# A change to a kernel

A Trainium2 kernel in Tile for eight cores. Each change is traced through the code before it is run; then its result is given, and at the end why.

## The inputs

From the reference program:

~~~python
kernel_name = 'mk_decoder_postln_d1_seqx_r2_5411ae'
~~~

The reference program's inputs, by name, type and shape, before any split over the cores:

~~~text
x: bfloat16 [8, 512, 512]
ctx_768: bfloat16 [8, 512, 384]
L0_attn_ln_gamma: bfloat16 [512]
L0_attn_ln_beta: bfloat16 [512]
L0_attn_w_qkv: bfloat16 [512, 3072]
L0_attn_w_out: bfloat16 [1024, 512]
L0_attn_log_temp: bfloat16 [1]
L0_xattn_Wq: bfloat16 [512, 512]
L0_xattn_bq: bfloat16 [512]
L0_xattn_Wk: bfloat16 [384, 512]
L0_xattn_bk: bfloat16 [512]
L0_xattn_Wv: bfloat16 [384, 512]
L0_xattn_bv: bfloat16 [512]
L0_xattn_Wo: bfloat16 [512, 512]
L0_xattn_bo: bfloat16 [512]
L0_ffn_W_fc: bfloat16 [2048, 512]
L0_ffn_b_fc: bfloat16 [2048]
L0_ffn_A_fc: bfloat16 [16, 512]
L0_ffn_B_fc: bfloat16 [2048, 16]
L0_ffn_W_proj: bfloat16 [512, 2048]
L0_ffn_b_proj: bfloat16 [512]
L0_ffn_A_proj: bfloat16 [16, 2048]
L0_ffn_B_proj: bfloat16 [512, 16]
~~~

## The kernel

This version passes the check below.

~~~python
from concourse import mybir
import concourse.bass as bass
from concourse.masks import make_identity
F32 = mybir.dt.float32
BF = mybir.dt.bfloat16
F16 = mybir.dt.float16
I32 = mybir.dt.int32
A = mybir.AluOpType
AF = mybir.ActivationFunctionType
AX = mybir.AxisListType
RG = [list(range(8))]
NCORE = ("core_a", "core_b", "hbm")
OFF = 1536.0
POTC = float.fromhex("0x1.fffffcp+0") / 127.0
def input_shard_spec():
    return {
        "x": (NCORE, None, None),
        "ctx_768": (NCORE, None, None),
        "L0_ffn_W_fc": (NCORE, None),
        "L0_ffn_B_fc": (NCORE, None),
        "L0_ffn_W_proj": (None, NCORE),
        "L0_ffn_A_proj": (None, NCORE),
    }
def kernel(tc, ins, outs):
    nc = tc.nc
    V, S, G, PE, SP = nc.vector, nc.scalar, nc.gpsimd, nc.tensor, nc.sync
    out = outs[0]
    import contextlib
    with contextlib.ExitStack() as es:
        P = es.enter_context(tc.sbuf_pool(name="const", bufs=1))
        W = es.enter_context(tc.sbuf_pool(name="work", bufs=2))
        psA = es.enter_context(tc.psum_pool(name="psA", bufs=2))
        psB = es.enter_context(tc.psum_pool(name="psB", bufs=4))
        def pa(dt=F32, shape=(128, 2, 512)):
            return psA.tile(list(shape), dt, name="pa", tag="pa")
        def pb(dt=F32, shape=(128, 512)):
            return psB.tile(list(shape), dt, name="pb", tag="pb")
        def const(shape, dt, name):
            return P.tile(shape, dt, name=name)
        xs = const([128, 4, 512], BF, "xs")
        SP.dma_start(out=xs[:], in_=ins["x"][0].rearrange("(t p) d -> p t d", p=128))
        gbr = const([8, 128], BF, "gbr")
        S.dma_start(out=gbr[0:4, :], in_=ins["L0_attn_ln_gamma"].rearrange("(k p) -> k p", p=128))
        S.dma_start(out=gbr[4:8, :], in_=ins["L0_attn_ln_beta"].rearrange("(k p) -> k p", p=128))
        lt = const([128, 1], BF, "lt")
        S.dma_start(out=lt[:], in_=ins["L0_attn_log_temp"][:].partition_broadcast(128))
        AR = es.enter_context(tc.tile_pool(name="arena", bufs=1))
        def at(kb, shape, dt, name):
            return AR.tile(shape, dt, name=name, offset=int(kb * 1024))
        wqkv = at(0, [128, 4, 3072], BF, "wqkv")
        wv_ = ins["L0_attn_w_qkv"].rearrange("(k p) n -> p k n", p=128)
        pid = SP.partition_id()
        wsl = at(116, [128, 4, 384], BF, "wsl")
        SP.dma_start(out=wsl[:], in_=wv_[:, :, bass.ds(pid * 384, 384)])
        for c in range(3):
            SP.dma_start(out=wqkv[:, :, c * 1024:(c + 1) * 1024], in_=wv_[:, :, c * 1024:(c + 1) * 1024])
        wosl = at(119, [128, 512], BF, "wosl")
        SP.dma_start(out=wosl[:], in_=ins["L0_attn_w_out"][bass.ds(pid * 128, 128), :])
        wfc = const([128, 2, 512], BF, "wfc")
        SP.dma_start(out=wfc[:], in_=ins["L0_ffn_W_fc"].rearrange("(t p) i -> p t i", p=128))
        wpj = const([128, 4, 256], BF, "wpj")
        SP.dma_start(out=wpj[:], in_=ins["L0_ffn_W_proj"].rearrange("(t p) f -> p t f", p=128))
        raw = [at(24 + 16 * i, [128, 8, 512], F32, f"raw{i}") for i in range(3)]
        ctx = const([128, 4, 384], BF, "ctx")
        SP.dma_start(out=ctx[:], in_=ins["ctx_768"][0].rearrange("(t p) d -> p t d", p=128))
        Wk = const([128, 3, 512], BF, "Wk")
        Wv = const([128, 3, 512], BF, "Wv")
        Wq = const([128, 4, 512], BF, "Wq")
        Wo = const([128, 4, 512], BF, "Wo")
        for t, n in ((Wk, "Wk"), (Wv, "Wv"), (Wq, "Wq"), (Wo, "Wo")):
            SP.dma_start(out=t[:], in_=ins["L0_xattn_" + n].rearrange("(k p) n -> p k n", p=128))
        afc = const([16, 512], BF, "afc")
        SP.dma_start(out=afc[:], in_=ins["L0_ffn_A_fc"][:])
        apj = const([16, 256], BF, "apj")
        SP.dma_start(out=apj[:], in_=ins["L0_ffn_A_proj"][:])
        bfc = const([128, 2, 16], BF, "bfc")
        SP.dma_start(out=bfc[:], in_=ins["L0_ffn_B_fc"].rearrange("(t p) r -> p t r", p=128))
        bpj = const([128, 4, 16], BF, "bpj")
        SP.dma_start(out=bpj[:], in_=ins["L0_ffn_B_proj"].rearrange("(t p) r -> p t r", p=128))
        wout = at(64, [128, 8, 512], BF, "wout")
        def colvec(name, nt, tag):
            t = const([128, nt], BF, tag)
            with nc.allow_non_contiguous_dma(reason="small bias vectors"):
                G.dma_start(out=t[:], in_=ins[name].rearrange("(t p) -> p t", p=128))
            f = const([128, nt], F32, tag + "f")
            G.tensor_copy(f[:], t[:])
            return f, t
        bqf, _ = colvec("L0_xattn_bq", 4, "bq")
        bkf, _ = colvec("L0_xattn_bk", 4, "bk")
        _, bvb = colvec("L0_xattn_bv", 4, "bv")
        bfcf, _ = colvec("L0_ffn_b_fc", 16, "bfcv")
        bob = const([128, 512], BF, "bob")
        bpb = const([128, 512], BF, "bpb")
        G.dma_start(out=bob[:], in_=ins["L0_xattn_bo"][:].partition_broadcast(128))
        G.dma_start(out=bpb[:], in_=ins["L0_ffn_b_proj"][:].partition_broadcast(128))
        idf = const([128, 128], F32, "idf")
        make_identity(nc, idf[:])
        idb = const([128, 128], BF, "idb")
        idh = const([128, 128], F16, "idh")
        V.tensor_copy(idb[:], idf[:])
        V.tensor_copy(idh[:], idf[:])
        ones = const([128, 128], BF, "ones")
        V.memset(ones[:], 1.0)
        c129 = const([128, 1], BF, "c129")
        V.memset(c129[:], 129.0)
        mhalf = const([128, 4], F32, "mhalf")
        V.memset(mhalf[:], -0.5)
        S.preload_act_table_set("natural_log_exp_and_others")
        def sc(name, n=1):
            return const([128, n], F32, name)
        def pot(dst, src, mul=None):
            if mul is not None:
                V.tensor_scalar(dst, src, mul, 1e-8, A.mult, A.max)
                V.tensor_scalar(dst, dst, POTC, None, A.mult)
            else:
                V.tensor_scalar(dst, src, 1e-8, POTC, A.max, A.mult)
            V.tensor_scalar(dst.bitcast(I32), dst.bitcast(I32), 0x7F800000, None, A.bitwise_and)
        nbar = [0]
        def xpart(src, k, name):
            dst = sc(name, k)
            p = pa(F32, (128, 8, 128)) if k > 4 else pb(F32, (128, 4, 128))
            for i in range(k):
                PE.matmul(p[:, i, :], lhsT=src[:, i:i + 1].to_broadcast([128, 128]), rhs=idf[:], start=True, stop=True)
            V.tensor_reduce(dst[:], p[:, 0:k, :], AX.X, A.max)
            return dst
        def gmax(src, k):
            nbar[0] += 1
            nm = f"gm{nbar[0]}"
            mine = xpart(src, k, nm + "m")
            ev = const([128, 8, k], F32, nm + "e")
            with tc.collective(replica_groups=RG, shared_outs=[ev[:]], sems=1) as cc:
                (recv,) = cc.sems
                cc.remote_dma_broadcast_einops(ev[:], mine[:], remote_sem=recv, repeat="R p f -> S p R f")
                cc.wait_inc(recv, 16, acquire=[ev[:]])
            dst = sc(nm, k)
            V.tensor_reduce(dst[:], ev[:].rearrange("p r k -> p k r"), AX.X, A.max)
            return dst
        junk = const([128, 2048], BF, "junk")
        def absmax(dst, src, eng=None):
            V.tensor_reduce(dst, src, AX.XY if len(src.shape) == 3 else AX.X, A.max, apply_absolute_value=True)
        def posmax(dst, src):
            V.tensor_scalar(junk[:, 0:src.free_size()], src, 1.0, 0.0, A.mult, A.max, accum_out=dst)
        def ln_stats(src, tag, tiles):
            n = len(tiles)
            st = W.tile([128, n, 6], F32, name="st", tag=f"st{n}")
            mv = W.tile([128, n, 2], F32, name="mv", tag=f"mv{n}")
            rs = const([128, n], F32, tag + "rs")
            nb = const([128, n], F32, tag + "nb")
            for i, t in enumerate(tiles):
                V.bn_stats(st[:, i, :], src(t))
                V.bn_aggr(mv[:, i, :], st[:, i, :])
            G.tensor_scalar(rs[:], mv[:, :, 1], 1e-5, None, A.add)
            G.tensor_tensor(rs[:], rs[:], mhalf[:, 0:n], A.pow)
            G.tensor_scalar(nb[:], mv[:, :, 0], -1.0, None, A.mult)
            G.tensor_tensor(nb[:], nb[:], rs[:], A.mult)
            return rs, nb
        pg = pb(BF, (128, 8))
        PE.transpose(pg[:], gbr[:], idb[0:8, 0:8])
        gcol = const([128, 8], F32, "gcol")
        V.tensor_copy(gcol[:], pg[:])
        gm_ = sc("gm_", 2)
        V.tensor_reduce(gm_[:], gcol[:].rearrange("p (a k) -> p a k", a=2), AX.X, A.max, apply_absolute_value=True)
        gmx = xpart(gm_, 2, "gmx")
        gsc = sc("gsc", 2)
        pot(gsc[:], gmx[:])
        V.tensor_scalar(gsc[:], gsc[:], 12582912.0, None, A.mult)
        for i in range(2):
            V.tensor_scalar(gcol[:, 4 * i:4 * i + 4], gcol[:, 4 * i:4 * i + 4], gsc[:, i:i + 1], gsc[:, i:i + 1], A.add, A.subtract)
        xh = at(104, [128, 4, 512], F32, "xh")
        for t in range(4):
            rs, nb = ln_stats(lambda t: xs[:, t, :], f"ln0{t}", [t])
            S.activation(xh[:, t, :], xs[:, t, :], AF.Identity, bias=nb[:], scale=rs[:])
        loc = sc("loc", 2)
        absmax(loc[:, 1:2], wsl[:])
        h = at(96, [128, 4, 512], F32, "h")
        hm = sc("hm", 4)
        for k in range(4):
            p = pb()
            for t in range(4):
                PE.transpose(p[:, t * 128:(t + 1) * 128], xh[:, t, k * 128:(k + 1) * 128], idf[:])
            S.activation(h[:, k, :], p[:], AF.Identity, bias=gcol[:, 4 + k:5 + k], scale=gcol[:, k:k + 1])
            absmax(hm[:, k:k + 1], h[:, k, :])
        V.tensor_reduce(loc[:, 0:1], hm[:], AX.X, A.max)
        g0 = gmax(loc, 2)
        s_hw = sc("s_hw", 2)
        pot(s_hw[:], g0[:, 0:2])
        s_h, s_w = s_hw[:, 0:1], s_hw[:, 1:2]
        i_hw = sc("i_hw", 2)
        V.reciprocal(i_hw[:], s_hw[:])
        i_h = i_hw[:, 0:1]
        bigw = sc("bigw")
        V.tensor_scalar(bigw[:], s_w, 12582912.0, None, A.mult)
        hT = at(112, [128, 4, 512], BF, "hT")
        for k in range(4):
            t16 = W.tile([128, 512], F16, name="h16", tag="t16")
            V.tensor_scalar(t16[:], h[:, k, :], i_h, OFF - 0.5 + 2.0 ** -9, A.mult, A.add)
            V.tensor_scalar(hT[:, k, :], t16[:], OFF, None, A.subtract)
        def transpose4(src, ident, nk, post):
            for k in range(nk):
                p = pb(BF, (128, 512))
                for t in range(4):
                    PE.transpose(p[:, t * 128:(t + 1) * 128], src[:, t, k * 128:(k + 1) * 128], ident[:])
                post(k, p)
        for c in range(6):
            for k in range(4):
                wsl_ = wqkv[:, k, c * 512:(c + 1) * 512]
                (G if c >= 4 else V).tensor_scalar(wsl_, wsl_, bigw[:], bigw[:], A.add, A.subtract)
        rm = sc("rm", 12)
        for i in (0, 1):
            for j in range(0, 8, 2):
                p = pa()
                for u in range(2):
                    c0 = i * 1024 + (j + u) * 128
                    for k in range(4):
                        PE.matmul(p[:, u, :], lhsT=wqkv[:, k, c0:c0 + 128], rhs=hT[:, k, :], start=k == 0, stop=k == 3)
                S.activation(raw[i][:, j:j + 2, :], p[:], AF.Identity)
                absmax(rm[:, i * 4 + j // 2:i * 4 + j // 2 + 1], raw[i][:, j:j + 2, :])
        for t in range(4):
            p = pa()
            for u in range(2):
                c0 = 2048 + u * 512
                for k in range(4):
                    PE.matmul(p[:, u, :], lhsT=hT[:, k, t * 128:(t + 1) * 128], rhs=wqkv[:, k, c0:c0 + 512], start=k == 0, stop=k == 3)
            S.activation(raw[2][:, 2 * t:2 * t + 2, :], p[:], AF.Identity)
            absmax(rm[:, 8 + t:9 + t], raw[2][:, 2 * t:2 * t + 2, :])
        rml = sc("rml", 4)
        absmax(rml[:, 1:2], wosl[:])
        absmax(rml[:, 2:3], wfc[:])
        absmax(rml[:, 3:4], wpj[:])
        V.tensor_reduce(rml[:, 0:1], rm[:], AX.X, A.max)
        g1 = gmax(rml, 4)
        s_q = sc("s_q")
        pot(s_q[:], g1[:, 0:1], s_h)
        i_q = sc("i_q")
        V.reciprocal(i_q[:], s_q[:])
        c1 = sc("c1")
        V.tensor_tensor(c1[:], s_h, i_q[:], A.mult)
        QT = at(72, [128, 8, 512], BF, "QT")
        KT = at(80, [128, 8, 512], BF, "KT")
        VV = at(88, [128, 8, 512], BF, "VV")
        offt = const([128, 1], F32, "offt")
        V.memset(offt[:], OFF - 0.5 + 2.0 ** -11)
        for j in range(8):
            for i, dst in ((0, QT), (1, KT)):
                t16 = W.tile([128, 512], F16, name="t16", tag=f"q16{i}")
                e1, e2 = (V, V) if i == 0 else (G, G)
                if j == 0 and i == 1:
                    S.activation(t16[:], raw[i][:, j, :], AF.Identity, bias=offt[:], scale=c1[:])
                else:
                    e1.tensor_scalar(t16[:], raw[i][:, j, :], c1[:], offt[:], A.mult, A.add)
                e2.tensor_scalar(dst[:, j, :], t16[:], OFF, None, A.subtract)
        for j in range(0, 8, 2):
            t16 = W.tile([128, 2, 512], F16, name="v16", tag="v16")
            G.tensor_scalar(t16[:], raw[2][:, j:j + 2, :], c1[:], offt[:], A.mult, A.add)
            G.tensor_scalar(VV[:, j:j + 2, :], t16[:], OFF, None, A.subtract)
        s_wo = sc("s_wo")
        pot(s_wo[:], g1[:, 1:2])
        bigo = sc("bigo")
        V.tensor_scalar(bigo[:], s_wo[:], 12582912.0, None, A.mult)
        G.dma_start(out=wout[:], in_=ins["L0_attn_w_out"].rearrange("(k p) n -> p k n", p=128))
        tmp = sc("tmp")
        S.activation(tmp[:], lt[:], AF.Exp)
        tmi = const([128, 1], I32, "tmi")
        V.tensor_scalar(tmi[:], tmp[:], 4096.0, -0.4999, A.mult, A.add)
        V.tensor_copy(tmp[:], tmi[:])
        dsc = sc("dsc")
        V.tensor_tensor(dsc[:], s_q[:], s_q[:], A.mult)
        V.tensor_scalar(dsc[:], dsc[:], tmp[:], 32.0 / 4096.0, A.mult, A.mult)
        Y = [at(16 * g, [128, 4, 4, 512], F16, f"Y{g}") for g in range(4)]
        ym = sc("ym", 16)
        for hp in range(8):
            g, hh = divmod(2 * hp, 4)
            for mt in range(4):
                pt = pa()
                for e in range(2):
                    o = e * 64
                    PE.matmul(pt[:, e, :], lhsT=KT[o:o + 64, hp, mt * 128:(mt + 1) * 128], rhs=QT[o:o + 64, hp, :], start=True, stop=True)
                S.activation(Y[g][:, hh:hh + 2, mt, :], pt[:], AF.Identity, scale=1.0 / 32.0)
            for e in range(2):
                yi = Y[g][:, hh + e, :, :].rearrange("p m n -> p (m n)").bitcast(I32)
                ab = W.tile([128, 1024], I32, name="ab", tag="ab")
                V.tensor_scalar(ab[:], yi, 0x7FFF7FFF, None, A.bitwise_and)
                posmax(ym[:, 2 * hp + e:2 * hp + e + 1], ab[:].bitcast(F16))
        ctxT = at(104, [128, 3, 512], BF, "ctxT")
        transpose4(ctx, idb, 3, lambda k, p: S.activation(ctxT[:, k, :], p[:], AF.Identity))
        KX = const([128, 4, 512], BF, "KX")
        VX = const([128, 4, 512], BF, "VX")
        for j in range(4):
            p = pb()
            for k in range(3):
                PE.matmul(p[:], lhsT=Wk[:, k, j * 128:(j + 1) * 128], rhs=ctxT[:, k, :], start=k == 0, stop=k == 2)
            S.activation(KX[:, j, :], p[:], AF.Identity, bias=bkf[:, j:j + 1])
            p = pb()
            for k in range(3):
                PE.matmul(p[:], lhsT=ctxT[:, k, j * 128:(j + 1) * 128], rhs=Wv[:, k, :], start=k == 0, stop=k == 2)
            S.activation(VX[:, j, :], p[:], AF.Identity)
        bx = const([128, 512], F32, "bx")
        p = pb()
        for k in range(4):
            PE.matmul(p[:], lhsT=bvb[:, k:k + 1].to_broadcast([128, 128]), rhs=Wo[:, k, :], start=k == 0, stop=k == 3)
        V.tensor_tensor(bx[:], p[:], bob[:], A.add)
        fsc = sc("fsc", 2)
        V.tensor_scalar(fsc[:], g1[:, 2:4], 1.0 / 127.0, None, A.mult)
        fin = sc("fin", 2)
        V.reciprocal(fin[:], fsc[:])
        fin2 = sc("fin2", 2)
        V.tensor_scalar(fin2[:], fin[:], 2.0, None, A.mult)
        fnb = sc("fnb", 2)
        V.tensor_scalar(fnb[:], fsc[:], -OFF, None, A.mult)
        wfc16 = wfc[:].bitcast(F16)
        V.tensor_scalar(wfc16, wfc[:], fin[:, 0:1], OFF, A.mult, A.add)
        wpj16 = wpj[:].bitcast(F16)
        V.tensor_scalar(wpj16, wpj[:], fin[:, 1:2], OFF, A.mult, A.add)
        p = pb(BF, (128, 1024))
        for t in range(2):
            PE.transpose(p[0:16, t * 128:(t + 1) * 128], bfc[:, t, :], idb[:])
        for t in range(4):
            PE.transpose(p[0:16, 256 + t * 128:256 + (t + 1) * 128], bpj[:, t, :], idb[:])
        bfcT = const([16, 256], BF, "bfcT")
        bpjT = const([16, 512], BF, "bpjT")
        V.tensor_scalar(bfcT[:], p[0:16, 0:256], fin2[0:16, 0:1], None, A.mult)
        V.tensor_scalar(bpjT[:], p[0:16, 256:768], fin2[0:16, 1:2], None, A.mult)
        wfT = const([128, 4, 256], BF, "wfT")
        wpT = const([128, 2, 512], BF, "wpT")
        p = pa(F32, (128, 4, 256))
        for ib in range(4):
            PE.matmul(p[:, ib, :], lhsT=afc[:, ib * 128:(ib + 1) * 128], rhs=bfcT[:], start=ib % 2 == 0, stop=False, skip_group_check=True)
            for t in range(2):
                PE.matmul(p[:, ib, t * 128:(t + 1) * 128], lhsT=wfc16[:, t, ib * 128:(ib + 1) * 128], rhs=idh[:], start=False, stop=True, skip_group_check=True)
        S.activation(wfT[:], p[:], AF.Identity, bias=fnb[:, 0:1], scale=fsc[:, 0:1])
        p = pa(F32, (128, 2, 512))
        for fb in range(2):
            PE.matmul(p[:, fb, :], lhsT=apj[:, fb * 128:(fb + 1) * 128], rhs=bpjT[:], start=True, stop=False, skip_group_check=True)
            for t in range(4):
                PE.matmul(p[:, fb, t * 128:(t + 1) * 128], lhsT=wpj16[:, t, fb * 128:(fb + 1) * 128], rhs=idh[:], start=False, stop=True, skip_group_check=True)
        S.activation(wpT[:], p[:], AF.Identity, bias=fnb[:, 1:2], scale=fsc[:, 1:2])
        yml = sc("yml")
        V.tensor_reduce(yml[:], ym[:], AX.X, A.max)
        g2 = gmax(yml, 1)
        s_d = sc("s_d")
        pot(s_d[:], g2[:], dsc[:])
        i_d = sc("i_d")
        V.reciprocal(i_d[:], s_d[:])
        c3 = sc("c3")
        V.tensor_tensor(c3[:], dsc[:], i_d[:], A.mult)
        eb = sc("eb")
        V.tensor_scalar(eb[:], s_d[:], -(OFF + 127.0), None, A.mult)
        pc = pb(F32, (128, 8))
        for j in range(8):
            for mt in range(4):
                PE.matmul(pc[:, j:j + 1], lhsT=VV[:, 2 * mt + j // 4, (j % 4) * 128:(j % 4) * 128 + 128], rhs=c129[:], start=mt == 0, stop=mt == 3)
        ncor = sc("ncor", 8)
        V.tensor_scalar(ncor[:], pc[:], -1.0, None, A.mult)
        am = sc("am", 16)
        EB = [y[:].bitcast(BF) for y in Y]
        sums = {}
        def expo(hp):
            g, hh = divmod(2 * hp, 4)
            ps = sums[hp] = pb(F32, (128, 8))
            for e in range(2):
                yv = Y[g][:, hh + e, :, :].rearrange("p m n -> p (m n)")
                ev_ = EB[g][:, hh + e, :, :]
                (G if hp else V).tensor_scalar(yv, yv, c3[:], offt[:], A.mult, A.add)
                S.activation(ev_.rearrange("p m n -> p (m n)"), yv, AF.Exp, bias=eb[:], scale=s_d[:])
                for nt in range(4):
                    c = e * 4 + nt
                    for mt in range(4):
                        PE.matmul(ps[:, c:c + 1], lhsT=ev_[:, mt, nt * 128:(nt + 1) * 128], rhs=ones[:, 0:1], start=mt == 0, stop=mt == 3)
        def norm(hp):
            g, hh = divmod(2 * hp, 4)
            rnb = W.tile([128, 8], BF, name="rnb", tag="rnb")
            with nc.allow_low_precision("softmax reciprocal in bf16"):
                V.reciprocal(rnb[:], sums[hp][:])
            p = pa()
            for c in range(8):
                PE.matmul(p[:, c // 4, (c % 4) * 128:(c % 4 + 1) * 128], lhsT=rnb[:, c:c + 1].to_broadcast([128, 128]), rhs=idb[:], start=True, stop=True)
            rb = W.tile([128, 2, 512], BF, name="rb", tag="rb")
            S.activation(rb[:], p[:], AF.Identity)
            for e in range(2):
                ev_ = EB[g][:, hh + e, :, :]
                V.tensor_tensor(ev_, ev_, rb[:, e, :].unsqueeze(1).to_broadcast([128, 4, 512]), A.mult)
                posmax(am[:, 2 * hp + e:2 * hp + e + 1], ev_.rearrange("p m n -> p (m n)"))
        for hp in range(8):
            expo(hp)
            if hp:
                norm(hp - 1)
        norm(7)
        aml = sc("aml")
        V.tensor_reduce(aml[:], am[:], AX.X, A.max)
        g3 = gmax(aml, 1)
        s_a = sc("s_a")
        pot(s_a[:], g3[:])
        i_a = sc("i_a")
        V.reciprocal(i_a[:], s_a[:])
        aoff = sc("aoff")
        V.memset(aoff[:], 128.5 + 2.0 ** -10)
        O = at(96, [128, 8, 512], F32, "O")
        om = sc("om", 8)
        for hp in range(8):
            g, hh = divmod(2 * hp, 4)
            for e in range(2):
                ev_ = EB[g][:, hh + e, :, :].rearrange("p m n -> p (m n)")
                k = "VVPAVVPVAVPVVAPV"[2 * hp + e]
                if k == "P":
                    G.tensor_scalar(ev_, ev_, i_a[:], aoff[:], A.mult, A.add)
                elif k == "A":
                    S.activation(ev_, ev_, AF.Identity, bias=aoff[:], scale=i_a[:])
                else:
                    V.tensor_scalar(ev_, ev_, i_a[:], aoff[:], A.mult, A.add)
            p = pb()
            for mt in range(4):
                for e in range(2):
                    hd = (2 * hp + e) * 64
                    PE.matmul(p[e * 64:e * 64 + 64, :], lhsT=VV[:, 2 * mt + hd // 512, hd % 512:hd % 512 + 64], rhs=EB[g][:, hh + e, mt, :], start=mt == 0, stop=mt == 3)
            S.activation(O[:, hp, :], p[:], AF.Identity, bias=ncor[:, hp:hp + 1])
            absmax(om[:, hp:hp + 1], O[:, hp, :])
        oml = sc("oml")
        V.tensor_reduce(oml[:], om[:], AX.X, A.max)
        g4 = gmax(oml, 1)
        s_aq = sc("s_aq")
        V.tensor_tensor(s_aq[:], s_a[:], s_q[:], A.mult)
        s_o = sc("s_o")
        pot(s_o[:], g4[:], s_aq[:])
        i_o = sc("i_o")
        V.reciprocal(i_o[:], s_o[:])
        c5 = sc("c5")
        V.tensor_tensor(c5[:], s_aq[:], i_o[:], A.mult)
        for k in range(8):
            V.tensor_scalar(wout[:, k, :], wout[:, k, :], bigo[:], bigo[:], A.add, A.subtract)
        OB = at(112, [128, 8, 512], BF, "OB")
        for j in range(0, 8, 2):
            t16 = W.tile([128, 2, 512], F16, name="t16", tag="t16")
            V.tensor_scalar(t16[:], O[:, j:j + 2, :], c5[:], offt[:], A.mult, A.add)
            V.tensor_scalar(OB[:, j:j + 2, :], t16[:], OFF, None, A.subtract)
        pm = sc("pm", 2)
        pp = [pa(), pa()]
        for i in range(2):
            for u in range(2):
                t = i * 2 + u
                for k in range(8):
                    PE.matmul(pp[i][:, u, :], lhsT=OB[:, k, t * 128:(t + 1) * 128], rhs=wout[:, k, :], start=k == 0, stop=k == 7)
            absmax(pm[:, i:i + 1], pp[i][:])
        pml = sc("pml")
        V.tensor_reduce(pml[:], pm[:], AX.X, A.max)
        g5 = gmax(pml, 1)
        s_y = sc("s_y")
        pot(s_y[:], g5[:], s_o[:])
        i_y = sc("i_y")
        V.reciprocal(i_y[:], s_y[:])
        c6 = sc("c6")
        V.tensor_tensor(c6[:], s_o[:], i_y[:], A.mult)
        res = const([128, 4, 512], F32, "res")
        x1 = at(96, [128, 4, 512], BF, "x1")
        x1T = at(100, [128, 4, 512], BF, "x1T")
        QX = at(104, [128, 4, 512], BF, "QX")
        OX = at(108, [128, 4, 512], BF, "OX")
        x2 = at(112, [128, 4, 512], BF, "x2")
        x2T = at(116, [128, 4, 512], BF, "x2T")
        WFT = at(32, [128, 8, 1024], BF, "WFT")
        WPT = at(48, [128, 8, 1024], BF, "WPT")
        for dst, src in ((WFT, wfT), (WPT, wpT)):
            with tc.collective(replica_groups=RG, shared_outs=[dst[:]], sems=1) as cc:
                (recv,) = cc.sems
                cc.remote_dma_broadcast_einops(dst[:], src[:].rearrange("p a b -> p (a b)"), remote_sem=recv, repeat="R p f -> S p R f")
                cc.wait_inc(recv, 16, acquire=[dst[:]])
        blocks = [(0, 2), (2, 2)]
        HT = [at(72 + 8 * b, [128, 16, 256], BF, f"HT{b}") for b in range(2)]
        def norm_T(src, bT, t0, n, tag, add):
            rs, nb = ln_stats(lambda t: res[:, t, :], tag, range(t0, t0 + n))
            for i, t in enumerate(range(t0, t0 + n)):
                S.activation(src[:, t, :], res[:, t, :], AF.Identity, bias=nb[:, i:i + 1], scale=rs[:, i:i + 1])
            for k in range(4):
                p = pb(BF, (128, 1024))
                for i, t in enumerate(range(t0, t0 + n)):
                    PE.transpose(p[:, i * 128:(i + 1) * 128], src[:, t, k * 128:(k + 1) * 128], idb[:])
                V.tensor_copy(bT[:, k, t0 * 128:(t0 + n) * 128], p[:, 0:n * 128])
            for i, t in enumerate(range(t0, t0 + n)):
                G.tensor_scalar(res[:, t, :], res[:, t, :], rs[:, i:i + 1], nb[:, i:i + 1], A.mult, A.add)
                G.tensor_tensor(res[:, t, :], res[:, t, :], add, A.add)
        for b, (t0, n) in enumerate(blocks):
            c0, cn = t0 * 128, n * 128
            for t in range(t0, t0 + n):
                t16 = W.tile([128, 512], F16, name="r16", tag="t16")
                S.activation(t16[:], pp[t // 2][:, t % 2, :], AF.Identity, bias=offt[:], scale=c6[:])
                V.scalar_tensor_tensor(res[:, t, :], t16[:], s_y[:], xs[:, t, :], A.mult, A.add)
            norm_T(x1, x1T, t0, n, f"ln1{b}", bx[:])
            for j in range(4):
                p = pb()
                for k in range(4):
                    PE.matmul(p[:, 0:cn], lhsT=Wq[:, k, j * 128:(j + 1) * 128], rhs=x1T[:, k, c0:c0 + cn], start=k == 0, stop=k == 3)
                if b == 0:
                    S.activation(QX[:, j, c0:c0 + cn], p[:, 0:cn], AF.Identity, bias=bqf[:, j:j + 1])
                else:
                    V.tensor_scalar(QX[:, j, c0:c0 + cn], p[:, 0:cn], bqf[:, j:j + 1], None, A.add)
        last_exp = None
        EX = {}
        def xexp(b, g):
            nonlocal last_exp
            t0, n = blocks[b]
            c0, cn = t0 * 128, n * 128
            E = EX[b, g] = at(8 * g, [128, 4, 4, cn], BF, f"E{b}{g}")
            for hh in range(0, 4, 2):
                for m2 in range(2):
                    pt = pa(F32, (128, 2, 2, 256))
                    for u in range(2):
                        mt = m2 * 2 + u
                        for e in range(2):
                            o = (hh + e) * 32
                            PE.matmul(pt[:, e, u, 0:cn], lhsT=KX[o:o + 32, g, mt * 128:(mt + 1) * 128], rhs=QX[o:o + 32, g, c0:c0 + cn], start=True, stop=True, tile_position=(o, 0))
                    last_exp = S.activation(E[:, hh:hh + 2, 2 * m2:2 * m2 + 2, :].rearrange("p a b c -> p a (b c)"), pt[:, :, :, 0:cn].rearrange("p a b c -> p a (b c)"), AF.Exp, scale=32.0 ** -0.5)
        def xav(b, g):
            t0, n = blocks[b]
            c0, cn = t0 * 128, n * 128
            E = EX[b, g]
            p = pb(F32, (128, 2, 256))
            for w in (1, 0):
                for mt in range(4):
                    for hh in range(4):
                        o = hh * 32
                        lhs = ones[:, 0:32] if w else VX[:, mt, g * 128 + o:g * 128 + o + 32]
                        PE.matmul(p[o:o + 32, w, 0:cn], lhsT=lhs, rhs=E[:, hh, mt, :], start=mt == 0, stop=mt == 3, tile_position=(0, o))
            rx = W.tile([128, 256], F32, name="rx", tag="rb")
            V.reciprocal(rx[:, 0:cn], p[:, 1, 0:cn])
            V.tensor_tensor(OX[:, g, c0:c0 + cn], p[:, 0, 0:cn], rx[:, 0:cn], A.mult)
        every = [at(8 * t, [128, 8, 512], BF, f"every{t}") for t in range(4)]
        ov = out.rearrange("b (t p) d -> t p b d", p=128)
        y = at(96, [128, 4, 512], BF, "y")
        def ffn_in(b):
            t0, n = blocks[b]
            c0, cn = t0 * 128, n * 128
            for t in range(t0, t0 + n):
                p = pb()
                for k in range(4):
                    PE.matmul(p[:], lhsT=OX[:, k, t * 128:(t + 1) * 128], rhs=Wo[:, k, :], start=k == 0, stop=k == 3)
                V.tensor_tensor(res[:, t, :], res[:, t, :], p[:], A.add)
            norm_T(x2, x2T, t0, n, f"ln2{b}", bpb[:])
            for f in range(16):
                p = pb()
                for k in range(4):
                    w0 = k * 256 + (f % 2) * 128
                    PE.matmul(p[:, 0:cn], lhsT=WFT[:, f // 2, w0:w0 + 128], rhs=x2T[:, k, c0:c0 + cn], start=k == 0, stop=k == 3)
                if b == 0:
                    V.tensor_scalar(HT[b][:, f, :], p[:, 0:cn], bfcf[:, f:f + 1], None, A.add)
                else:
                    S.activation(HT[b][:, f, :], p[:, 0:cn], AF.Gelu, bias=bfcf[:, f:f + 1])
        def ffn_out(b):
            t0, n = blocks[b]
            for t in range(t0, t0 + n):
                p = pb()
                for f in range(16):
                    PE.matmul(p[:], lhsT=HT[b][:, f, (t - t0) * 128:(t - t0 + 1) * 128], rhs=WPT[:, f // 2, (f % 2) * 512:(f % 2) * 512 + 512], start=f == 0, stop=f == 15)
                V.tensor_tensor(res[:, t, :], res[:, t, :], p[:], A.add)
                rs, nb = ln_stats(lambda t: res[:, t, :], f"ln3{t}", [t])
                V.tensor_scalar(y[:, t, :], res[:, t, :], rs[:], nb[:], A.mult, A.add)
                with tc.collective(replica_groups=RG, shared_outs=[every[t][:]], sems=1) as cc:
                    (recv,) = cc.sems
                    cc.remote_dma_broadcast_einops(every[t][:], y[:, t, :], remote_sem=recv, repeat="R p f -> S p R f")
                    cc.wait_inc(recv, 16, acquire=[every[t][:]])
                SP.dma_start(out=ov[t], in_=every[t][:])
        units = [(b, g) for b in range(2) for g in range(4)]
        for i, (b, g) in enumerate(units):
            xexp(b, g)
            if i:
                xav(*units[i - 1])
            if i == 4:
                ffn_in(0)
        xav(*units[-1])
        with tc.issue_after(last_exp.ins):
            for f in range(0, 16, 4):
                S.activation(HT[0][:, f:f + 4, :], HT[0][:, f:f + 4, :], AF.Gelu)
            ffn_in(1)
            ffn_out(0)
            ffn_out(1)
~~~

## The check

Each version is built for the chip and then run in the instruction-level simulator with its race detector on. The run must end, and the outputs must be finite and agree with the reference within bounds. A version can fail by a data race, a semaphore race, a deadlock, NaN or inf, wrong values, a read of memory that it has not written, or a refusal by the build. The simulator fills memory that was never written with NaN and refuses most reads of bytes that still belong to an earlier tile. Tile gives a tile its slot at its first write; tiles of one tag take their slots in the order in which the code first writes them, while other ready work may be reordered; a deadlock over slots is found when the kernel is built.

## Change 1, to the kernel above

~~~diff
--- before.py
+++ after.py
@@ -37,6 +37,19 @@
             return psB.tile(list(shape), dt, name="pb", tag="pb")
         def const(shape, dt, name):
             return P.tile(shape, dt, name=name)
+        idf = const([128, 128], F32, "idf")
+        make_identity(nc, idf[:])
+        idb = const([128, 128], BF, "idb")
+        idh = const([128, 128], F16, "idh")
+        V.tensor_copy(idb[:], idf[:])
+        V.tensor_copy(idh[:], idf[:])
+        ones = const([128, 128], BF, "ones")
+        V.memset(ones[:], 1.0)
+        c129 = const([128, 1], BF, "c129")
+        V.memset(c129[:], 129.0)
+        mhalf = const([128, 4], F32, "mhalf")
+        V.memset(mhalf[:], -0.5)
+        S.preload_act_table_set("natural_log_exp_and_others")
         xs = const([128, 4, 512], BF, "xs")
         SP.dma_start(out=xs[:], in_=ins["x"][0].rearrange("(t p) d -> p t d", p=128))
         gbr = const([8, 128], BF, "gbr")
@@ -77,35 +90,20 @@
         SP.dma_start(out=bfc[:], in_=ins["L0_ffn_B_fc"].rearrange("(t p) r -> p t r", p=128))
         bpj = const([128, 4, 16], BF, "bpj")
         SP.dma_start(out=bpj[:], in_=ins["L0_ffn_B_proj"].rearrange("(t p) r -> p t r", p=128))
-        wout = at(64, [128, 8, 512], BF, "wout")
+        wout = at(108, [128, 8, 512], BF, "wout")
         def colvec(name, nt, tag):
             t = const([128, nt], BF, tag)
             with nc.allow_non_contiguous_dma(reason="small bias vectors"):
-                G.dma_start(out=t[:], in_=ins[name].rearrange("(t p) -> p t", p=128))
-            f = const([128, nt], F32, tag + "f")
-            G.tensor_copy(f[:], t[:])
-            return f, t
-        bqf, _ = colvec("L0_xattn_bq", 4, "bq")
-        bkf, _ = colvec("L0_xattn_bk", 4, "bk")
-        _, bvb = colvec("L0_xattn_bv", 4, "bv")
-        bfcf, _ = colvec("L0_ffn_b_fc", 16, "bfcv")
+                SP.dma_start(out=t[:], in_=ins[name].rearrange("(t p) -> p t", p=128))
+            return t, const([128, nt], F32, tag + "f")
+        bqb, bqf = colvec("L0_xattn_bq", 4, "bq")
+        bkb, bkf = colvec("L0_xattn_bk", 4, "bk")
+        bvb, _ = colvec("L0_xattn_bv", 4, "bv")
+        bfcb, bfcf = colvec("L0_ffn_b_fc", 16, "bfcv")
         bob = const([128, 512], BF, "bob")
         bpb = const([128, 512], BF, "bpb")
-        G.dma_start(out=bob[:], in_=ins["L0_xattn_bo"][:].partition_broadcast(128))
-        G.dma_start(out=bpb[:], in_=ins["L0_ffn_b_proj"][:].partition_broadcast(128))
-        idf = const([128, 128], F32, "idf")
-        make_identity(nc, idf[:])
-        idb = const([128, 128], BF, "idb")
-        idh = const([128, 128], F16, "idh")
-        V.tensor_copy(idb[:], idf[:])
-        V.tensor_copy(idh[:], idf[:])
-        ones = const([128, 128], BF, "ones")
-        V.memset(ones[:], 1.0)
-        c129 = const([128, 1], BF, "c129")
-        V.memset(c129[:], 129.0)
-        mhalf = const([128, 4], F32, "mhalf")
-        V.memset(mhalf[:], -0.5)
-        S.preload_act_table_set("natural_log_exp_and_others")
+        SP.dma_start(out=bob[:], in_=ins["L0_xattn_bo"][:].partition_broadcast(128))
+        SP.dma_start(out=bpb[:], in_=ins["L0_ffn_b_proj"][:].partition_broadcast(128))
         def sc(name, n=1):
             return const([128, n], F32, name)
         def pot(dst, src, mul=None):
@@ -143,17 +141,14 @@
         def ln_stats(src, tag, tiles):
             n = len(tiles)
             st = W.tile([128, n, 6], F32, name="st", tag=f"st{n}")
-            mv = W.tile([128, n, 2], F32, name="mv", tag=f"mv{n}")
+            mv = const([128, n, 2], F32, tag + "mv")
             rs = const([128, n], F32, tag + "rs")
-            nb = const([128, n], F32, tag + "nb")
             for i, t in enumerate(tiles):
                 V.bn_stats(st[:, i, :], src(t))
                 V.bn_aggr(mv[:, i, :], st[:, i, :])
             G.tensor_scalar(rs[:], mv[:, :, 1], 1e-5, None, A.add)
             G.tensor_tensor(rs[:], rs[:], mhalf[:, 0:n], A.pow)
-            G.tensor_scalar(nb[:], mv[:, :, 0], -1.0, None, A.mult)
-            G.tensor_tensor(nb[:], nb[:], rs[:], A.mult)
-            return rs, nb
+            return rs, mv[:, :, 0]
         pg = pb(BF, (128, 8))
         PE.transpose(pg[:], gbr[:], idb[0:8, 0:8])
         gcol = const([128, 8], F32, "gcol")
@@ -168,8 +163,8 @@
             V.tensor_scalar(gcol[:, 4 * i:4 * i + 4], gcol[:, 4 * i:4 * i + 4], gsc[:, i:i + 1], gsc[:, i:i + 1], A.add, A.subtract)
         xh = at(104, [128, 4, 512], F32, "xh")
         for t in range(4):
-            rs, nb = ln_stats(lambda t: xs[:, t, :], f"ln0{t}", [t])
-            S.activation(xh[:, t, :], xs[:, t, :], AF.Identity, bias=nb[:], scale=rs[:])
+            rs, mu = ln_stats(lambda t: xs[:, t, :], f"ln0{t}", [t])
+            V.tensor_scalar(xh[:, t, :], xs[:, t, :], mu, rs[:], A.subtract, A.mult)
         loc = sc("loc", 2)
         absmax(loc[:, 1:2], wsl[:])
         h = at(96, [128, 4, 512], F32, "h")
@@ -201,10 +196,12 @@
                 for t in range(4):
                     PE.transpose(p[:, t * 128:(t + 1) * 128], src[:, t, k * 128:(k + 1) * 128], ident[:])
                 post(k, p)
+        nbigw = sc("nbigw")
+        V.tensor_scalar(nbigw[:], bigw[:], -1.0, None, A.mult)
         for c in range(6):
             for k in range(4):
                 wsl_ = wqkv[:, k, c * 512:(c + 1) * 512]
-                (G if c >= 4 else V).tensor_scalar(wsl_, wsl_, bigw[:], bigw[:], A.add, A.subtract)
+                (G if c >= 4 else V).tensor_scalar(wsl_, wsl_, bigw[:], nbigw[:], A.add, A.add)
         rm = sc("rm", 12)
         for i in (0, 1):
             for j in range(0, 8, 2):
@@ -243,21 +240,24 @@
         for j in range(8):
             for i, dst in ((0, QT), (1, KT)):
                 t16 = W.tile([128, 512], F16, name="t16", tag=f"q16{i}")
-                e1, e2 = (V, V) if i == 0 else (G, G)
-                if j == 0 and i == 1:
-                    S.activation(t16[:], raw[i][:, j, :], AF.Identity, bias=offt[:], scale=c1[:])
-                else:
-                    e1.tensor_scalar(t16[:], raw[i][:, j, :], c1[:], offt[:], A.mult, A.add)
-                e2.tensor_scalar(dst[:, j, :], t16[:], OFF, None, A.subtract)
+                e = V if i == 0 or j == 0 else G
+                e.tensor_scalar(t16[:], raw[i][:, j, :], c1[:], offt[:], A.mult, A.add)
+                e.tensor_scalar(dst[:, j, :], t16[:], -OFF, None, A.add)
         for j in range(0, 8, 2):
             t16 = W.tile([128, 2, 512], F16, name="v16", tag="v16")
             G.tensor_scalar(t16[:], raw[2][:, j:j + 2, :], c1[:], offt[:], A.mult, A.add)
-            G.tensor_scalar(VV[:, j:j + 2, :], t16[:], OFF, None, A.subtract)
+            G.tensor_scalar(VV[:, j:j + 2, :], t16[:], -OFF, None, A.add)
         s_wo = sc("s_wo")
         pot(s_wo[:], g1[:, 1:2])
         bigo = sc("bigo")
         V.tensor_scalar(bigo[:], s_wo[:], 12582912.0, None, A.mult)
-        G.dma_start(out=wout[:], in_=ins["L0_attn_w_out"].rearrange("(k p) n -> p k n", p=128))
+        SP.dma_start(out=wout[:], in_=ins["L0_attn_w_out"].rearrange("(k p) n -> p k n", p=128))
+        nbigo = sc("nbigo")
+        V.tensor_scalar(nbigo[:], bigo[:], -1.0, None, A.mult)
+        for k in range(8):
+            G.tensor_scalar(wout[:, k, :], wout[:, k, :], bigo[:], nbigo[:], A.add, A.add)
+        for f, b in ((bqf, bqb), (bkf, bkb), (bfcf, bfcb)):
+            G.tensor_copy(f[:], b[:])
         tmp = sc("tmp")
         S.activation(tmp[:], lt[:], AF.Exp)
         tmi = const([128, 1], I32, "tmi")
@@ -354,37 +354,34 @@
         am = sc("am", 16)
         EB = [y[:].bitcast(BF) for y in Y]
         sums = {}
-        def expo(hp):
-            g, hh = divmod(2 * hp, 4)
-            ps = sums[hp] = pb(F32, (128, 8))
-            for e in range(2):
-                yv = Y[g][:, hh + e, :, :].rearrange("p m n -> p (m n)")
-                ev_ = EB[g][:, hh + e, :, :]
-                (G if hp else V).tensor_scalar(yv, yv, c3[:], offt[:], A.mult, A.add)
-                S.activation(ev_.rearrange("p m n -> p (m n)"), yv, AF.Exp, bias=eb[:], scale=s_d[:])
-                for nt in range(4):
-                    c = e * 4 + nt
-                    for mt in range(4):
-                        PE.matmul(ps[:, c:c + 1], lhsT=ev_[:, mt, nt * 128:(nt + 1) * 128], rhs=ones[:, 0:1], start=mt == 0, stop=mt == 3)
-        def norm(hp):
-            g, hh = divmod(2 * hp, 4)
-            rnb = W.tile([128, 8], BF, name="rnb", tag="rnb")
+        def expo(i):
+            g, hh = divmod(i, 4)
+            ps = sums[i] = pb(F32, (128, 4))
+            yv = Y[g][:, hh, :, :].rearrange("p m n -> p (m n)")
+            ev_ = EB[g][:, hh, :, :]
+            (G if i >= 2 else V).tensor_scalar(yv, yv, c3[:], offt[:], A.mult, A.add)
+            S.activation(ev_.rearrange("p m n -> p (m n)"), yv, AF.Exp, bias=eb[:], scale=s_d[:])
+            for nt in range(4):
+                for mt in range(4):
+                    PE.matmul(ps[:, nt:nt + 1], lhsT=ev_[:, mt, nt * 128:(nt + 1) * 128], rhs=ones[:, 0:1], start=mt == 0, stop=mt == 3)
+        def norm(i):
+            g, hh = divmod(i, 4)
+            rnb = W.tile([128, 4], BF, name="rnb", tag="rnb")
             with nc.allow_low_precision("softmax reciprocal in bf16"):
-                V.reciprocal(rnb[:], sums[hp][:])
-            p = pa()
-            for c in range(8):
-                PE.matmul(p[:, c // 4, (c % 4) * 128:(c % 4 + 1) * 128], lhsT=rnb[:, c:c + 1].to_broadcast([128, 128]), rhs=idb[:], start=True, stop=True)
-            rb = W.tile([128, 2, 512], BF, name="rb", tag="rb")
+                V.reciprocal(rnb[:], sums[i][:])
+            p = pb()
+            for c in range(4):
+                PE.matmul(p[:, c * 128:(c + 1) * 128], lhsT=rnb[:, c:c + 1].to_broadcast([128, 128]), rhs=idb[:], start=True, stop=True)
+            rb = W.tile([128, 512], BF, name="rb", tag="rb")
             S.activation(rb[:], p[:], AF.Identity)
-            for e in range(2):
-                ev_ = EB[g][:, hh + e, :, :]
-                V.tensor_tensor(ev_, ev_, rb[:, e, :].unsqueeze(1).to_broadcast([128, 4, 512]), A.mult)
-                posmax(am[:, 2 * hp + e:2 * hp + e + 1], ev_.rearrange("p m n -> p (m n)"))
-        for hp in range(8):
-            expo(hp)
-            if hp:
-                norm(hp - 1)
-        norm(7)
+            ev_ = EB[g][:, hh, :, :]
+            V.tensor_tensor(ev_, ev_, rb[:].unsqueeze(1).to_broadcast([128, 4, 512]), A.mult)
+            posmax(am[:, i:i + 1], ev_.rearrange("p m n -> p (m n)"))
+        for i in range(16):
+            expo(i)
+            if i:
+                norm(i - 1)
+        norm(15)
         aml = sc("aml")
         V.tensor_reduce(aml[:], am[:], AX.X, A.max)
         g3 = gmax(aml, 1)
@@ -425,21 +422,27 @@
         V.reciprocal(i_o[:], s_o[:])
         c5 = sc("c5")
         V.tensor_tensor(c5[:], s_aq[:], i_o[:], A.mult)
+        OB = at(64, [128, 8, 512], BF, "OB")
+        for j in range(0, 8, 2):
+            t16 = W.tile([128, 2, 512], F16, name="o16", tag="v16")
+            if j < 4:
+                V.tensor_scalar(t16[:], O[:, j:j + 2, :], c5[:], offt[:], A.mult, A.add)
+                V.tensor_scalar(OB[:, j:j + 2, :], t16[:], -OFF, None, A.add)
+            else:
+                S.activation(t16[:], O[:, j:j + 2, :], AF.Identity, bias=offt[:], scale=c5[:])
+                (V if j < 6 else G).tensor_scalar(OB[:, j:j + 2, :], t16[:], -OFF, None, A.add)
+        pm = sc("pm", 4)
+        pp = [pa(), pa()]
+        def oproj(t, k):
+            PE.matmul(pp[t // 2][:, t % 2, :], lhsT=OB[:, k, t * 128:(t + 1) * 128], rhs=wout[:, k, :], start=k == 0, stop=k == 7)
         for k in range(8):
-            V.tensor_scalar(wout[:, k, :], wout[:, k, :], bigo[:], bigo[:], A.add, A.subtract)
-        OB = at(112, [128, 8, 512], BF, "OB")
-        for j in range(0, 8, 2):
-            t16 = W.tile([128, 2, 512], F16, name="t16", tag="t16")
-            V.tensor_scalar(t16[:], O[:, j:j + 2, :], c5[:], offt[:], A.mult, A.add)
-            V.tensor_scalar(OB[:, j:j + 2, :], t16[:], OFF, None, A.subtract)
-        pm = sc("pm", 2)
-        pp = [pa(), pa()]
-        for i in range(2):
-            for u in range(2):
-                t = i * 2 + u
-                for k in range(8):
-                    PE.matmul(pp[i][:, u, :], lhsT=OB[:, k, t * 128:(t + 1) * 128], rhs=wout[:, k, :], start=k == 0, stop=k == 7)
-            absmax(pm[:, i:i + 1], pp[i][:])
+            for t in range(2):
+                oproj(t, k)
+        for t in range(2, 4):
+            for k in range(8):
+                oproj(t, k)
+        for t in range(4):
+            absmax(pm[:, t:t + 1], pp[t // 2][:, t % 2, :])
         pml = sc("pml")
         V.tensor_reduce(pml[:], pm[:], AX.X, A.max)
         g5 = gmax(pml, 1)
@@ -466,16 +469,19 @@
         blocks = [(0, 2), (2, 2)]
         HT = [at(72 + 8 * b, [128, 16, 256], BF, f"HT{b}") for b in range(2)]
         def norm_T(src, bT, t0, n, tag, add):
-            rs, nb = ln_stats(lambda t: res[:, t, :], tag, range(t0, t0 + n))
-            for i, t in enumerate(range(t0, t0 + n)):
-                S.activation(src[:, t, :], res[:, t, :], AF.Identity, bias=nb[:, i:i + 1], scale=rs[:, i:i + 1])
-            for k in range(4):
-                p = pb(BF, (128, 1024))
-                for i, t in enumerate(range(t0, t0 + n)):
-                    PE.transpose(p[:, i * 128:(i + 1) * 128], src[:, t, k * 128:(k + 1) * 128], idb[:])
-                V.tensor_copy(bT[:, k, t0 * 128:(t0 + n) * 128], p[:, 0:n * 128])
-            for i, t in enumerate(range(t0, t0 + n)):
-                G.tensor_scalar(res[:, t, :], res[:, t, :], rs[:, i:i + 1], nb[:, i:i + 1], A.mult, A.add)
+            for t in range(t0, t0 + n):
+                rs, mu = ln_stats(lambda t: res[:, t, :], f"{tag}{t}", [t])
+                V.tensor_scalar(src[:, t, :], res[:, t, :], mu, rs[:], A.subtract, A.mult)
+                p = pb(BF, (128, 4, 128))
+                for k in range(4):
+                    PE.transpose(p[:, k, :], src[:, t, k * 128:(k + 1) * 128], idb[:])
+                if src is x1 and t0 == 0:
+                    S.activation(bT[:, :, t * 128:(t + 1) * 128], p[:], AF.Identity)
+                else:
+                    V.tensor_copy(bT[:, :, t * 128:(t + 1) * 128], p[:])
+                nb = W.tile([128, 1], F32, name="nb", tag="nb")
+                G.tensor_scalar(nb[:], mu, -1.0, rs[:], A.mult, A.mult)
+                G.tensor_scalar(res[:, t, :], res[:, t, :], rs[:], nb[:], A.mult, A.add)
                 G.tensor_tensor(res[:, t, :], res[:, t, :], add, A.add)
         for b, (t0, n) in enumerate(blocks):
             c0, cn = t0 * 128, n * 128
@@ -488,7 +494,7 @@
                 p = pb()
                 for k in range(4):
                     PE.matmul(p[:, 0:cn], lhsT=Wq[:, k, j * 128:(j + 1) * 128], rhs=x1T[:, k, c0:c0 + cn], start=k == 0, stop=k == 3)
-                if b == 0:
+                if b == 0 and j % 2:
                     S.activation(QX[:, j, c0:c0 + cn], p[:, 0:cn], AF.Identity, bias=bqf[:, j:j + 1])
                 else:
                     V.tensor_scalar(QX[:, j, c0:c0 + cn], p[:, 0:cn], bqf[:, j:j + 1], None, A.add)
@@ -550,8 +556,8 @@
                 for f in range(16):
                     PE.matmul(p[:], lhsT=HT[b][:, f, (t - t0) * 128:(t - t0 + 1) * 128], rhs=WPT[:, f // 2, (f % 2) * 512:(f % 2) * 512 + 512], start=f == 0, stop=f == 15)
                 V.tensor_tensor(res[:, t, :], res[:, t, :], p[:], A.add)
-                rs, nb = ln_stats(lambda t: res[:, t, :], f"ln3{t}", [t])
-                V.tensor_scalar(y[:, t, :], res[:, t, :], rs[:], nb[:], A.mult, A.add)
+                rs, mu = ln_stats(lambda t: res[:, t, :], f"ln3{t}", [t])
+                V.tensor_scalar(y[:, t, :], res[:, t, :], mu, rs[:], A.subtract, A.mult)
                 with tc.collective(replica_groups=RG, shared_outs=[every[t][:]], sems=1) as cc:
                     (recv,) = cc.sems
                     cc.remote_dma_broadcast_einops(every[t][:], y[:, t, :], remote_sem=recv, repeat="R p f -> S p R f")
~~~

### Trace

1. Hunks in order.
- `idf`, `idb`, `idh`, `ones`, `c129`, `mhalf` and the table preload move to the top.
- `wout` moves from `at(64, ...)` to `at(108, ...)`; the bias DMAs go from G to SP, and the F32 copies are postponed.
- `ln_stats` keeps `mv` as a const, drops `nb` and returns the mean; `xh` is made on V with subtract/mult.
- `wqkv` rounding uses `bigw`, `nbigw` with add/add.
- QT/KT/VV use `-OFF` with add; `wout` is loaded by SP, rounded early on G, and the bias copies follow.
- `expo`/`norm` go per head (16 trips); the broadcast goes from tag `pa` to `pb`, `rb` to [128,512].
- `OB` moves from 112 to 64; its staging uses tag `v16`; `oproj` is interleaved and `pm` has 4 columns.
- `norm_T` goes per tile; QX copies are split over S and V; the final normalisation uses `mu`.

2. Constants first. Is anything read before it is written? `make_identity` writes `idf`, then V casts it to `idb` and `idh`. The later readers (`PE.transpose(pg[:], gbr[:], idb[0:8, 0:8])`, `mhalf[:, 0:n]`) follow in the code under the same names. The move only makes these writes earlier.

3. Biases. `colvec` returns `(t, f)`: `bqb, bqf`, `bkb, bkf`, `bvb, _`, `bfcb, bfcf`. Does each F32 copy have a writer before its reader? `for f, b in ((bqf, bqb), (bkf, bkb), (bfcf, bfcb))` stands after the VV loop; `bkf` is first read at KX, `bqf` at QX and `bfcf` in `ffn_in`, all later. The `bvf` tile is never written, but nothing reads it. `bvb` is the BF tile that the bx matmul wants.

4. Arena map around the moved tiles, in KiB per partition:
- `wqkv` 4·3072·2 = 24: 0–24.
- `raw0` 24–40, `raw1` 40–56, `raw2` 56–72.
- `QT` 72–80, `KT` 80–88, `VV` 88–96.
- `h` 4·512·4 = 8: 96–104; `xh` 104–112.
- `hT` 4·512·2 = 4: 112–116; `wsl` 116–119; `wosl` 119–120.
- `Y0`..`Y3` 0–64.
- `ctxT` 3·512·2 = 3: 104–107.
- new `wout` 8·512·2 = 8: 108–116.
- new `OB` 64–72.
- `O` 8·512·4 = 16: 96–112. No hunk touches `O = at(96, [128, 8, 512], F32, "O")`; the hunk ending at `g3` and the one beginning near `c5` leave it as printed.

5. Is the first write of `wout` free to happen? `SP.dma_start(out=wout[:], ...)` needs 108–116, held before by `xh` (108–112) and `hT` (112–116). `xh` is last read by the PE transposes for `h`, and `hT` by the `raw` matmuls. Both finish without needing `wout`, so the DMA gets its bytes. `ctxT` ends at 107, a KiB below. This placement is sound as far as the load.

6. Does `O` meet `wout`? `O` covers 96–112 and `wout` 108–116, so 108–112 is shared: the last 4 KiB of `O` (planes `O[:, 6, :]` and `O[:, 7, :]`) lie on `wout[:, 0:4, :]`. What matters is the lifetimes.
- `wout` is written by the DMA and by G: `G.tensor_scalar(wout[:, k, :], wout[:, k, :], bigo[:], nbigo[:], A.add, A.add)`.
- Its last readers are the matmuls in `oproj`: `PE.matmul(pp[t // 2][:, t % 2, :], lhsT=OB[:, k, ...], rhs=wout[:, k, :], ...)`.
- `O` is first written by `S.activation(O[:, hp, :], p[:], AF.Identity, ...)` at hp = 0.

A tile's bytes are released only after all its accessors, and a new tile takes its whole range at its first write. So `O`'s first write waits for `wout`'s release, hence for the last `oproj` (t = 3, k = 7).

7. Can that `oproj` run without `O`? It reads `OB[:, 7, ...]`, written at j = 6 from `t16`, which is `S.activation(t16[:], O[:, j:j + 2, :], ..., scale=c5[:])`. `c5` further needs `g4`, taken from `om`, taken from `O`. Thus O(hp=0) → release of `wout` → oproj → OB → O. That is a closed cycle.

8. Could the opposite allocation order open it, with `O` placed first and `wout` after? The tags differ, so program order alone does not forbid it. The `wout` load depends only on bytes freed at the end of the `raw` phase and is traced early. `O` depends on matmuls over `EB` after `i_a`, hence on `g3`, on all 16 trips of `norm`, on `g2`, and so on. The load is ready several collectives before `O`, and nothing printed holds it back. `wout` therefore takes its slot first. In the old layout the map was `wout` 64–72, `O` 96–112, `OB` 112–120, disjoint; moving `OB` to 64 is harmless, while moving `wout` to 108 is not.

9. Remaining places, briefly.
- `V.tensor_scalar(xh[:, t, :], xs[:, t, :], mu, rs[:], A.subtract, A.mult)`: both [128,1] scalars are F32, so they have the same dtype, as the Trainium skill's Vector page requires of a pair of pointer scalars. The value (x−mean)·rs equals the old x·rs+nb up to rounding.
- (w + big) + (−big) is the same fp32 arithmetic as the subtraction.
- `ln_stats` names: "ln00".."ln03", then "ln100", "ln101", "ln112", "ln113", then "ln200" and so on, then "ln30".."ln33"; none repeats.

10. PSUM of the softmax. At trip 0 `expo(0)` takes one `pb`. At trip i `expo(i)` takes another, and `norm(i-1)` takes a third for `p` after reading `sums[i-1]`. At most three of four are needed, so trip 8 and `norm(15)` fit. Four columns of 128 F32 fill one 2 KiB bank. Each group in `ps` closes over mt before the next `start`, so clearing the bank's bits loses nothing.

11. `oproj` interleaves t = 0 and t = 1 over k. `pp[0][:, 0, :]` and `pp[0][:, 1, :]` are 512 F32 each, so separate banks; the PSUM page makes a start clear one bank only. `pm` has 4 columns and `absmax` writes all four. The new `pb(BF, (128, 4, 128))` is 1 KiB, one bank.

12. Weighing. The overlap of 108–112 KiB between live `wout` and `O` is certain, and the wait it creates feeds back on itself. If the overlap were not guarded, `oproj` would read bytes taken by `O`, but slot handling at the first write comes earlier and is resolved while scheduling. The forecast is a slot deadlock reported when the kernel is built.

Verdict before the run: it deadlocks (chance of passing: 3 in 100).

### Result

The version deadlocked.

~~~text
concourse.bass_interp.DeadlockException: Deadlock detected!
Tile O_1436 (needed by I-1449, InstActivation from kernel.py::412) is waiting for a slot of tag 'offset=98304 bytes=16384 bufs=1 align_bytes=32' of pool 'arena' (bufs=1); live tiles on the bytes of that tag's free slots: wout_167.
Tile pb_1492 (needed by I-1493, InstMatmult from kernel.py::411) is waiting for a slot of tag 'pb' (without tag= or offset=, a tile's tag is its name) of pool 'psB' (bufs=4); all of that tag's slots are held by pb_1440, pb_1453, pb_1466, pb_1479.
If the tiles on a line above must be live at the same time, raise bufs= for their tag or give some of them another tag.
If tiles on the same bytes must be live at the same time, give one of them other bytes, for example with offset= or a larger ring window.
Core 0, ins I-1450, InstTensorReduce from kernel.py::138 deadlocked waiting for instruction I-1449, InstActivation from kernel.py::412 to complete in instruction I-1450
Core 0, ins I-1463, InstTensorReduce from kernel.py::138 deadlocked waiting for instruction I-1462, InstActivation from kernel.py::412 to complete in instruction I-1463
Core 0, ins I-1494, InstMatmult from kernel.py::411 deadlocked waiting for instruction I-1493, InstMatmult from kernel.py::411 to start in instruction I-1494
Core 0, ins I-1495, InstMatmult from kernel.py::411 deadlocked waiting for instruction I-1493, InstMatmult from kernel.py::411 to start in instruction I-1495
Core 0, ins I-1497, InstMatmult from kernel.py::411 deadlocked waiting for instructi
~~~

## Trying a fix

Steps 6 and 7 found it: `O_1436`, offset 98304 (96 KiB), 16384 bytes, waits on `wout_167`; `pb_1492` likely only queues behind the stalled `O` copies. `wout` needs bytes disjoint from `O` and `OB`. 112–120 keeps its early load; its earlier holders `hT`, `wsl`, `wosl` are finished.

~~~diff
--- before.py
+++ after.py
@@ -91,5 +91,5 @@
         bpj = const([128, 4, 16], BF, "bpj")
         SP.dma_start(out=bpj[:], in_=ins["L0_ffn_B_proj"].rearrange("(t p) r -> p t r", p=128))
-        wout = at(108, [128, 8, 512], BF, "wout")
+        wout = at(112, [128, 8, 512], BF, "wout")
         def colvec(name, nt, tag):
             t = const([128, nt], BF, tag)
~~~

`O` ends at 112 KiB, where `wout` now starts, and `OB` stays at 64–72, so `O` no longer waits for `oproj`. The load additionally waits for the last reads of `wsl` and `wosl`, both before `g1`. `x2` and `x2T` follow only after `oproj`, and the arena still ends at 120 KiB. The remaining risk is a numerical or race fault in the later hunks, which the deadlock hid; their traces look sound. Chance of passing: 90 in 100.

The patched version passed the check.

The run confirms that `wout` at 112–120 KiB removes the deadlock and that the later hunks, taken together, hold under the check. It singles out none of those hunks, and the patched version was not run on a chip. The patch cures the fault for the check and gives up no part of the change: `wout` is still loaded and rounded early, and `OB` stays at 64.

## Why change 1 failed

The rule that decides it is the slot statement under the check: a tile takes its slot, here its whole byte range, at its first write. That write waits while a live tile holds any of those bytes. Before the change `wout` lay at 64–72, clear of `O` at 96–112 and `OB` at 112–120, so all three could be live together.

On a chip. The build stops while the instructions are being ordered, so no program exists and nothing reaches a chip.

The trace in hindsight. The forecast was right, for the right cause. The deciding steps 6 and 7 hold: the shared bytes and the ring. Step 8 names the right tile as placed first, but its sentence that program order alone does not forbid the opposite order is false. Of tiles placed by offset that overlap, Tile keeps the first writes in program order, each waiting for the last use of the tiles written earlier on its bytes, whatever their tags. The code writes `wout` before `O`, so the order did not depend on the load being ready sooner. The message's "live tiles on the bytes of that tag's free slots: wout_167" confirms that order.

The points of steps 9 to 11 were not put to the test in the simulator by the version that deadlocked. The patched version keeps those lines and passed. Step 10 counts `pb` only in the softmax; the full `pb` of the message likely belongs to the later `O` loop, where it follows from the stalled copies.

To carry over. When a change moves a tile to another fixed arena offset, list the tiles whose bytes it now overlaps. For each such pair, ask whether any use of the tile written first depends on the tile written after it; if one does, the two wait for each other.
